# A change to a kernel

A Trainium2 kernel in raw Bass. Each change is traced through the code before it is run; then its result is given, and at the end why.

## The inputs

From the reference program:

~~~python
kernel_name = 'mk_gps_d1_gnn_r8_6ba634'
~~~

The reference program's inputs, by name, type and shape:

~~~text
x: float32 [6250, 256]
src: int32 [200000]
dst: int32 [200000]
L0_gnn_W_l: float32 [256, 256]
L0_gnn_b_l: float32 [256]
L0_gnn_W_r: float32 [256, 256]
L0_gnn_W_ln: float32 [256, 256]
L0_mix_w_qkv: float32 [256, 768]
L0_mix_b_qkv: float32 [768]
L0_mix_kln_g: float32 [32]
L0_mix_kln_b: float32 [32]
L0_mix_vln_g: float32 [32]
L0_mix_vln_b: float32 [32]
L0_mix_w1: float32 [256, 256]
L0_mix_b1: float32 [256]
L0_mix_w2: float32 [256, 256]
L0_mix_b2: float32 [256]
L0_ffn_Wr: float32 [256, 8]
L0_ffn_W1s: float32 [256, 1024]
L0_ffn_b1s: float32 [1024]
L0_ffn_W2s: float32 [1024, 256]
L0_ffn_b2s: float32 [256]
L0_ffn_W1p: float32 [8, 256, 1024]
L0_ffn_b1p: float32 [8, 1024]
L0_ffn_W2p: float32 [8, 1024, 256]
L0_ffn_b2p: float32 [8, 256]
~~~

## The kernel

This version passes the check below. Parts that the changes do not touch are left out, as marked.

~~~python
import concourse.bass as bass
from concourse import mybir
from contextlib import ExitStack
F32 = mybir.dt.float32
I16 = mybir.dt.int16
I32 = mybir.dt.int32
U32 = mybir.dt.uint32
ALU = mybir.AluOpType
ACT = mybir.ActivationFunctionType
AX = mybir.AxisListType.X
RMAX = bass.bass_isa.ReduceOp.max
IND = bass.IndirectOffsetOnAxis
ds = bass.ds
P = 128
NODES, D = 6250, 256
EDGES = 200000
NT = -(-NODES // P)
NP = NT * P
KD = D // P
U = 6
RING = 4
KT = 7
KI = -(-NT // KT)
NKV = NT
SLOT = ((0, 1), (2, 3), (4, 5), (6,))
assert KI * KT == NT
NI = -(-EDGES // (P * U * RING))
# ... lines 28 to 34 stand in the diff
KF = F // P
E, TOPK = 8, 2
AHEAD = 2
PADROWS = NP + P
AREA = NP + P
SLOTS = E * AREA + P
BOTH = 2 * P
LAG = -(-(E * (BOTH - 1) + 1) // (TOPK * P))
PICK = LAG + 1
FIRST = PICK + 1
TILES = NT - 1
HOLD = TILES - 1
GO = HOLD + 3
# ... lines 48 to 65 left out
Q = U // 2
# ... lines 67 to 69 left out
class Plan:
    def __init__(self, eng, **parts):
        self.eng, self.parts = eng, parts
        self.n, self.p, self.q, self.i, self.now, self.touched = (
            eng.alloc_register(n) for n in ("step", "tile", "second", "singles", "now", "touched"))
        self.last_pair, self.open, self.single = (eng.alloc_register(n) for n in ("last_pair", "open", "single"))
        for r, v in ((self.n, 0), (self.p, 0), (self.q, 1), (self.i, 0),
                     (self.last_pair, GO - 1), (self.open, OPEN), (self.single, SINGLE)):
            eng.reg_mov(r, v)
        self.until = {}
        for name, spans in parts.items():
            self.until[name] = eng.alloc_register(f"until_{name}")
            eng.reg_mov(self.until[name], spans[0][1] if spans[0][0] == 0 else 0)
    def look(self, touched):
        self.eng.reg_mov(self.touched, touched)
        self.eng.reg_mov(self.now, BLANK)
        with self.eng.If_lt(self.n, self.touched):
            self.eng.reg_mov(self.now, self.n)
    def rest(self):
        return self.eng.Fori(self.eng.snap(self.n, min_val=0, max_val=TOTAL), TOTAL)
    def left(self):
        self.eng.reg_mov(self.now, self.n)
# ... lines 92 to 98 left out
    def tile(self):
        return self.eng.snap(self.p, min_val=0, max_val=NT - 1)
    def behind(self):
        return self.eng.snap(self.q, min_val=1, max_val=NT)
    def part(self):
        return self.eng.snap(self.i, min_val=0, max_val=STEPS // EACH - 1)
    def start(self, marks):
        for name, spans in self.parts.items():
            for at, end in spans:
                if at in marks:
                    with self.eng.If_eq(self.n, at):
                        self.eng.reg_mov(self.until[name], end)
    def advance(self):
# ... lines 112 to 119 left out
        with eng.If_lt(self.last_pair, self.n):
            self.start((GO, CLOSE))
            with eng.If_eq(self.n, BLANK):
                eng.reg_mov(self.n, OPEN)
# ... lines 124 to 135 left out
class Word:
    def __init__(self, eng, row, most, name="word"):
        self.eng, self.row, self.most = eng, row, most
        self.word = eng.alloc_register(name)
    def look_up(self, it):
        self.eng.reg_mov(self.word, self.eng.value_load(self.row[:, ds(NI - it, 1)], min_val=0, max_val=self.most))
    def now(self):
        return self.eng.snap(self.word, min_val=0, max_val=self.most)
class Own:
    def __init__(self, eng, sem, ready):
        self.eng, self.sem, self.ready = eng, sem, ready
        self.done = eng.alloc_register("own_done")
        eng.reg_mov(self.done, 0)
# ... lines 149 to 160 left out
def gps_layer(nc, x, idx, dst, wl, bl, wr, wln, wkv, bkv, wq, bq, kvg, kvb, w1, b1, w2, b2, wrt,
# ... lines 162 to 164 left out
    with ctx:
        def sb(name, shape, dt=F32):
            return ctx.enter_context(nc.sbuf_tensor(name, shape, dt))
# ... lines 168 to 203 left out
        region = sb("region", [P, NT * D + RING * U * RW])
        x_s = region[:, 0:NT * D].rearrange("p (t d) -> p t d", d=D)
        ring = [region[:, NT * D + b * U * RW:][:, 0:U * RW].rearrange("p (u d) -> p u d", d=RW) for b in range(RING)]
        at = 0
        w1p_s, w2p_s = [], []
        for h in range(2):
            w1p_s.append(region[:, at:at + KD * F].rearrange("p (k f) -> p k f", f=F))
            w2p_s.append(region[:, at + KD * F:at + 2 * KD * F].rearrange("p (j d) -> p j d", d=D))
            at += 2 * KD * F
        hid2_s = region[:, at:at + 2 * F].rearrange("p (j t) -> p j t", t=BOTH)
        at += 2 * F
        b2p_s = region[:, at:at + E * D].rearrange("p (e d) -> p e d", d=D)
        b1p_s = region[:, at + E * D:at + E * (D + KF)].rearrange("p (e j) -> p e j", j=KF)
        assert at + E * (D + KF) <= NT * D
        late = sb("late", [P, NT * RW])
        agg_s = late[:, :].rearrange("p (t d) -> p t d", d=RW)
        dst_s = sb("dst_s", [P, (NG + 2) * U], I16)
        row_s = sb("row_s", [P, (NG + 2) * U], mybir.dt.uint8)
        node_s = sb("node_s", [P, NG + 2])
# ... lines 223 to 229 stand in the diff
        part_s = sb("part_s", [P, RW])
        NS = NG + 2
        span_s = sb("span_s", [1, 2 * NS], I32)
        word_s = sb("word_s", [1, 3, NI + 1], I32)
        hot_flat = onehot[:, :, :].rearrange("p a b -> p (a b)")
        tile_i = hot_flat[:, 0:2 * NS].bitcast(I32)
        xg_s = [late[:, (1 + h) * RW:][:, 0:RW] for h in range(2)]
        yg_s = [late[:, (3 + k) * RW:][:, 0:D] for k in range(EACH)]
        gb2_s = [late[:, (3 + EACH + h) * RW:][:, 0:D] for h in range(2)]
        tick_s = [late[0:1, (5 + EACH) * RW + h * KF:][:, 0:KF] for h in range(4)]
        pad_s = late[:, (6 + EACH) * RW:(7 + EACH) * RW]
        stok_s = [sb(f"stok_s{k}", [P, 1], I32) for k in range(EACH)]
# ... lines 242 to 246 left out
        stok2_s = sb("stok2_s", [P, 2], I32)
        next2_s = sb("next2_s", [P, 2], I32)
        gate2_s = sb("gate2_s", [P, 2])
        pick_s = sb("pick_s", [1, 2], I32)
        pad_i = sb("pad_i", [1, E], I32)
# ... lines 252 to 256 left out
        dst32_s = flat[:, 0:(NG + 2) * U].bitcast(I32)
        node_i = flat[:, (NG + 2) * U:(NG + 2) * U + NS].bitcast(I32)
        rel_s = flat[:, 0:(NG + 2) * U]
# ... lines 260 to 265 left out
        list_rows = down_flat[0:1, 2 * Q * NS:2 * Q * NS + 4 * NI]
# ... lines 267 to 296 left out
        posi_s = sb("posi_s", [P, TOPK], I32)
# ... lines 298 to 301 left out
        tabi_s = late[0:1, tab_at + 4 * LIST:tab_at + 7 * LIST].bitcast(I32).rearrange("p (a b) -> p a b", b=LIST)
        tab_at += 7 * LIST
        own_up, own_down = [w1p_s[0], w1p_s[1]], [w2p_s[0], w2p_s[1]]
        for h in range(2):
            own_up.append(late[:, tab_at:tab_at + KD * F].rearrange("p (k f) -> p k f", f=F))
            own_down.append(late[:, tab_at + KD * F:tab_at + 2 * KD * F].rearrange("p (j d) -> p j d", d=D))
# ... lines 308 to 312 left out
        nti_s = sb("nti_s", [1, 2, E], I32)
# ... lines 314 to 318 left out
        p_c = pb("p_c", [P, 2, D])
        p_h = [pb(f"p_h{i}", [P, 4, P]) for i in range(2)]
        p_y = pb("p_y", [P, 2, D])
        p_kv = [(p_a[:, :, :].rearrange("p a b -> p (a b)"), p_c[:, :, :].rearrange("p a b -> p (a b)"),
                 p_h[0][:, :, :].rearrange("p a b -> p (a b)"), p_h[1][:, :, :].rearrange("p a b -> p (a b)"))[i % 4]
                for i in range(NT)]
        p_win, p_place = p_agg0[0:QW, 0:RW], p_agg1[:, 0:RW]
        p_mix, p_gnn = (p_a[:, i:i + 2, :].rearrange("p a b -> p (a b)") for i in (0, 2))
        HALF = KF // 2
        up_bank = (p_h[0], p_h[1], p_a)
        h_wide = [up_bank[j // 2 % 3][:, j % 2 * 2:j % 2 * 2 + 2, :].rearrange("p a b -> p (a b)") for j in range(KF)]
        h_one = [p_h[j // HALF][:, j % HALF, :] for j in range(KF)]
        y_bank = (p_y[:, 0, :], p_mix)
# ... lines 332 to 338 stand in the diff
            pick taken rows rin rb dt dtc dh dgl dy dyg dw1 dw2
            bp w1p0 w1p1 w2p0 w2p1 pads tok0 tok1 bias0 bias1 xg0 xg1 yt ytc yh ygl yy yg0 yg1 yg2 yg3 scat
            lu0 lu1 lu2 lu3 ld0 ld1 ld2 ld3 lh lgl ly lacc""".split()
        S = {n: sem(f"s_{n}") for n in names}
        s_row = [sem(f"s_row{b}") for b in range(RING)]
        block = ctx.enter_context(nc.Block())
        def rows(ap, t, n=P):
            return ap[ds(t * n, n), :]
        def at_group(it, b):
# ... lines 348 to 353 stand in the diff
                 (wkv_s[:, :, :], wkv), (bkv_s[:, :], bkv)]
        loads_late = [(triu_s[:, :], triu), (eoff_s[:, :], eoff), (wl_s[:, :, :], wl),
                      (wr_s[:, :, :], wr), (wln_s[:, :, :], wln), (bl_s[:, :], bl),
                      (wq_s[:, :, :], wq), (bq_s[:, :], bq), (kvg_s[:, :], kvg),
                      (kvb_s[:, :], kvb), (w1_s[:, :, :], w1), (b1_s[:, :], b1), (w2_s[:, :, :], w2),
                      (b2_s[:, :], b2), (wrt_s[:, :, :], wrt), (b1s_s[:, :], b1s),
                      (b2s_s[:, :], b2s), (hmask_s[:, :, :], hmask)]
        for i, of in enumerate((kvg, kvb)):
            for r in range(P // HC):
                loads_late.append((kcol_s[r * HC:(r + 1) * HC, i:i + 1], of[0:1, 0:HC].rearrange("o d -> d o")))
        WLATE = 16 * len(loads_late)
        WTS = 16 * len(loads)
        @block.sync
        def _(sp):
            for c in range(NT // XCH):
                sp.dma_start(x_s[:, c * XCH:(c + 1) * XCH, :],
                             x[c * XCH * P:(c + 1) * XCH * P, :].rearrange("(t p) d -> p t d", p=P)
# ... lines 371 to 377 stand in the diff
            sp.dma_start(out[NP:NP + P // 2, :], zero_s[0:P // 2, :]).then_inc(S["ost"], 16)
            sp.wait_ge(S["xnst"], 16 * (NT // XCH))
            for to, of in loads_late:
                sp.dma_start(to, of).then_inc(S["wlate"], 16)
            sp.wait_ge(S["span"], 2)
# ... lines 383 to 388 stand in the diff
            e_r, o_r, picks = (sp.alloc_register(n) for n in ("expert", "first_row", "picks"))
            for r in (e_r, o_r, picks):
                sp.reg_mov(r, 0)
            plan = Plan(sp, first=FIRSTS, second=SECONDS, pick=PICKING)
            def look_up_pick():
                sp.reg_add(picks, picks, 1)
                sp.wait_ge(S["const"], 3)
                sp.wait_ge(S["pick"], picks)
                sp.reg_mov(e_r, sp.value_load(pick_s[0:1, 0:1], min_val=0, max_val=E - 1))
                sp.reg_mov(o_r, sp.value_load(pick_s[0:1, 1:2], min_val=0, max_val=SLOTS - BOTH))
                sp.sem_inc(S["taken"], 1)
            def load_pair():
                e = sp.snap(e_r, min_val=0, max_val=E - 1)
                o = sp.snap(o_r, min_val=0, max_val=SLOTS - BOTH)
                d = sp.snap(picks, min_val=1, max_val=PAIRS)
# ... lines 404 to 407 left out
                sp.dma_start(rows2_s[:, :, :], slot_d[ds(o, BOTH), :].rearrange("(h p) w -> p h w", p=P)
                             ).then_inc(S["rows"], 16)
                sp.wait_ge(S["dh"], d * KF)
                sp.dma_start(w1p_s[0], w1p[ds(e, 1), :, :].squeeze(0).rearrange("(k p) f -> p k f", p=P)
                             ).then_inc(S["dw1"], 16)
                sp.wait_ge(S["dy"], d)
                sp.dma_start(w2p_s[0], w2p[ds(e, 1), :, :].squeeze(0).rearrange("(j p) d -> p j d", p=P)
                             ).then_inc(S["dw2"], 16)
            def node(it):
                p, q = plan.tile(), plan.behind()
                with plan.during("first"):
                    sp.wait_ge(S["x2"], p + 1)
                    sp.dma_start(xr_s[:, :], rows(x, at_tile(p))).then_inc(S["xr"], 16)
                    sp.dma_start(xnr_s[:, :], rows(xn_d, at_tile(p))).then_inc(S["xnr"], 16)
# ... lines 422 to 424 left out
                with plan.during("second"):
                    sp.wait_ge(S["o"], q + 1)
                    sp.dma_start(rows(out, q * -1 + NT), o_s[:, :]).then_inc(S["ost"], 16)
                with plan.opening():
                    opening()
            flag, turned = sp.alloc_register("flag"), sp.alloc_register("turned")
            def load_weights(h, s):
                e = sp.value_load(tabi_s[0:1, 0, ds(s, 1)], min_val=0, max_val=E - 1)
                return (lambda: sp.dma_start(w1p_s[1 - h], w1p[ds(e, 1), :, :].squeeze(0).rearrange("(k p) f -> p k f", p=P)
                                             ).then_inc(S[f"w1p{h}"], 16),
                        lambda: sp.dma_start(w2p_s[1 - h], w2p[ds(e, 1), :, :].squeeze(0).rearrange("(j p) d -> p j d", p=P)
                                             ).then_inc(S[f"w2p{h}"], 16))
            def load_rows(h, s):
                o = sp.value_load(tabi_s[0:1, 1, ds(s, 1)], min_val=0, max_val=SLOTS - P)
                sp.dma_start(xg_s[h], slot_d[ds(o, P), :]).then_inc(S[f"xg{h}"], 16)
# ... lines 440 to 445 left out
            def opening():
                sp.wait_ge(S["padi"], 1)
                for e in range(E):
                    o = sp.value_load(pad_i[0:1, e:e + 1], min_val=0, max_val=SLOTS - P)
                    sp.dma_start(slot_d[ds(o, P), :], pad_s).then_inc(S["pads"], 16)
# ... lines 451 to 468 left out
            def single(i, k):
                h = k % 2
                s, n = i * EACH + k, i * (EACH // 2) + k // 2
                o = sp.value_load(tabi_s[0:1, 1, ds(s + AHEAD, 1)], min_val=0, max_val=SLOTS - P)
                same = sp.value_load(tabi_s[0:1, 2, ds(s + AHEAD, 1)], min_val=0, max_val=1)
                sp.reg_mov(turned, sp.snap(s + 1))
# ... lines 475 to 477 left out
                sp.dma_start(xg_s[h], slot_d[ds(o, P), :]).then_inc(S[f"xg{h}"], 16)
                sp.reg_mov(flag, same)
# ... lines 480 to 488 left out
                    sp.wait_ge(S["yy"], s + 1)
                    sp.dma_start(tick_s[2 + h], w1p[0, 0:1, 0:KF]).then_inc(S[f"w2p{h}"], 16)
            def step(it):
                with plan.singles():
                    i = plan.part()
                    for k in range(EACH):
                        single(i, k)
                with sp.Else():
                    node(it)
            sp.wait_ge(S["c1"], 1)
            word = Word(sp, word_s[0:1, 0, :], WIDE * (TOTAL + 1) - 1)
            word.look_up(KI)
# ... lines 501 to 506 stand in the diff
                with plan.left():
                    step(None)
                    plan.advance()
            for h in range(2):
                sp.wait_ge(S[f"w1p{h}"], 16 * (STEPS // 2 + 1))
                sp.wait_ge(S[f"w2p{h}"], 16 * (STEPS // 2 + 1))
                sp.wait_ge(S[f"xg{h}"], 16 * (STEPS // 2 + 1))
            sp.wait_ge(S["yh"], STEPS * KF + HALF)
            sp.wait_ge(S["yy"], STEPS)
            for e in (2, 3):
                for load in own_weights(e):
                    load()
# ... lines 519 to 528 left out
        def _(pool):
            nc.gpsimd.memset(ones_s[:, :], 1.0).then_inc(S["const"], 1)
            nc.gpsimd.memset(eps_s[:, :], EPS)
            nc.gpsimd.memset(zero_s[:, :], 0.0).then_inc(S["const"], 1)
            for b in range(PADG):
                nc.gpsimd.memset(ring[b][:, :, 0:D], 0.0)
            for b in range(RING):
                last = nc.gpsimd.memset(ring[b][:, :, D:RW], 1.0)
            last.then_inc(S["const"], 1)
            pool.wait_ge(S["const"], 3)
            for i in (2, 3):
                pool.dma_start(out[NP + i * P // 4:NP + (i + 1) * P // 4, :], zero_s[0:P // 4, :]
                               ).then_inc(S["scat"], 16)
                pool.dma_start(slot_d[SLOTS - P + i:SLOTS - P + i + 1, 0:D], zero_s[0:1, :]).then_inc(S["sc"], 16)
            pool.wait_ge(S["ext"], 1)
            nc.gpsimd.partition_all_reduce(extr_s[:, :], ext_s[:, :], P, RMAX).then_inc(S["extr"], 1)
# ... lines 545 to 550 stand in the diff
                pool.wait_ge(S["pass_"], group)
                for u in range(U):
                    pool.indirect_dma_start(
                        out=ring[b][:, u, 0:D], out_offset=None, in_=xn_d,
                        in_offset=IND(ap=idx_s[:, b, u:u + 1], axis=0)).then_inc(s_row[b], 16)
                pool.reg_add(group, group, 1)
            for b in range(PADG, RING):
                gather_edges(b)
            with pool.Fori(1, KI) as it:
                for b in range(RING):
                    gather_edges(b)
            spread = pool.alloc_register("spread")
            def scatter_slots():
# ... lines 564 to 569 left out
            def add_pair(h):
                pool.wait_ge(S["const"], 3)
                pool.wait_ge(S["dyg"], pairs)
                pool.wait_ge(S["scat"], added)
# ... lines 574 to 576 left out
            def add_single(k):
                pool.wait_ge(S["const"], 3)
                pool.wait_ge(S[f"yg{k}"], units)
                pool.wait_ge(S["scat"], added)
# ... lines 581 to 583 left out
                pool.reg_add(added, added, 16)
            def step(gather):
                for b in range(RING):
# ... lines 587 to 593 left out
                    if b == 2:
                        with plan.during("spread"):
                            scatter_slots()
                        with plan.during("add"):
                            add_pair(1)
                            pool.reg_add(added, added, 32)
# ... lines 600 to 604 left out
            pool.reg_mov(spread, 1)
            pool.wait_ge(S["span"], 2)
            word = Word(pool, word_s[0:1, 0, :], WIDE * (TOTAL + 1) - 1)
            word.look_up(KI)
            pairs, units, added, stored = (pool.alloc_register(n) for n in ("pairs", "units", "added", "stored"))
            pool.reg_mov(pairs, 1)
            pool.reg_mov(units, 2)
            pool.reg_mov(added, 32)
            pool.reg_mov(stored, 16 * (FIRST - 2))
            plan = Plan(pool, first=FIRSTS, second=SECONDS, add=ADDING, spread=SPREADING)
            with pool.Fori(KI, NI) as it:
                plan.look(word.now() >> RING)
# ... lines 617 to 631 left out
        def _(act):
# ... lines 633 to 677 left out
            for n in ("tc", "relu", "g1"):
                act.sem_inc(S[n], 1)
            act.sem_inc(S["gl"], KF)
            act.sem_inc(S["xfp"], 1)
            pairs = act.alloc_register("pairs")
            act.reg_mov(pairs, 0)
            plan = Plan(act, first=FIRSTS, second=SECONDS, pair=PAIRING, pick=PICKING)
            def pair(at, between):
                act.reg_add(pairs, pairs, 1)
                k = act.snap(pairs, min_val=1, max_val=PAIRS)
                act.wait_ge(S["rb"], k)
                for j in range(KF):
                    if j == at:
# ... lines 691 to 695 left out
            def copy_pair():
                act.wait_ge(S["dt"], act.snap(pairs, min_val=0, max_val=PAIRS - 1) + 2)
# ... lines 698 to 779 left out
            def step(it):
                with plan.singles():
                    if it is not None:
                        word.look_up(it + 1)
                    i = plan.part()
# ... lines 785 to 792 left out
            word.look_up(KI)
            with act.Fori(KI, NI) as it:
                plan.look(word.now() >> RING)
# ... lines 796 to 814 left out
        def _(dve):
            V = nc.vector
            own = Own(dve, S["own_dve"], (S["const"], 3))
            for n in ("x2", "o", "pos", "pay", "rin", "taken", "dyg", "yg0", "yg1", "yg2", "yg3"):
                dve.sem_inc(S[n], 1)
            def layer_norm(c):
# ... lines 821 to 827 left out
                V.tensor_scalar(ve_s[:, 0:XCH], mv_s[:, :, 1:2].squeeze(2), EPS, None, ALU.add).then_inc(S["ve"], 1)
                dve.wait_ge(S["sd"], c + 1)
                own.step(V.reciprocal(rs_s[:, 0:XCH], sd_s[:, 0:XCH]))
                V.scalar_tensor_tensor(out=nb_s[:, :], in0=mv_s[:, :, 0:1].squeeze(2), scalar=-1.0, in1=rs_s[:, 0:XCH],
                                       op0=ALU.mult, op1=ALU.mult).then_inc(S["nrm"], 1)
                for j in range(BY_ACT, XCH):
                    xj = x_s[:, c * XCH + j, :]
                    i = V.tensor_scalar(xj, xj, mv_s[:, j, 0:1], rs_s[:, j:j + 1], ALU.subtract, ALU.mult)
                i.then_inc(S["xn"], 1)
            by_group = dst_s[:, :].rearrange("p (g u) -> p g u", u=U)
            paired = by_group.rearrange("p g (j r) -> p g j r", r=2)
            def extents():
                dve.wait_ge(S["dstin"], 16)
                def pads_first(to):
                    V.tensor_copy(to[:, 0:2 * U], dst32_s[:, NG * U:])
                    return V.tensor_copy(to[:, 2 * U:], dst32_s[:, 0:NG * U])
                own.step(pads_first(dst_s))
                most, least = (ext_s[:, i * Q * NS:(i + 1) * Q * NS].rearrange("p (g j) -> p g j", j=Q) for i in range(2))
                for to, op in ((most, ALU.max), (least, ALU.min)):
# ... lines 847 to 854 stand in the diff
                    extents()
            dve.wait_ge(S["wts"], WTS)
            dve.wait_ge(S["extr"], 1)
            most, neg = (extr_s[:, i * Q * NS:(i + 1) * Q * NS].rearrange("p (g j) -> p g j", j=Q) for i in range(2))
            V.tensor_reduce(gmax_s, most, AX, ALU.max)
            V.tensor_reduce(gneg_s, neg, AX, ALU.max)
            own.step(V.tensor_tensor(span4_s, most, neg, ALU.add))
            V.tensor_copy(tile_i[:, 0:NS], gmax_s)
            V.tensor_scalar(tile_i[:, NS:], gneg_s, -1.0, None, ALU.mult)
            own.step(V.tensor_reduce(wide_s, span4_s, AX, ALU.max))
            V.tensor_scalar(span_s[0:1, :], tile_i[0:1, :], 7, None, ALU.arith_shift_right).then_inc(S["span"], 1)
            dve.sem_inc(S["added"], 1)
            dve.sem_inc(S["part"], 1)
# ... lines 868 to 872 left out
            touch, other, word, spare_s = (list_rows[:, i * NI:(i + 1) * NI] for i in range(4))
            def group_of(row, b):
                return row[0:1, RING + 1 - b:][:, 0:RING * (NI - 1) + 1:RING]
            wide_f = wide_s[0:1, :]
            dve.wait_ge(S["span"], 1)
            own.step(V.tensor_reduce(touch, span_s[0:1, 2:NS].rearrange("p (i b) -> p i b", b=RING), AX, ALU.max))
            n = 1
            while n < NI:
                V.tensor_tensor(other[:, n:NI], touch[:, n:NI], touch[:, 0:NI - n], ALU.max)
# ... lines 882 to 888 left out
            def pack(row, total, spare, terms):
                terms = [(group_of(source, b + shift), float(first * base ** b))
                         for source, shift, first, base in terms for b in range(RING)]
                for i, (part, factor) in enumerate(terms):
                    to = word_s[:, row, 1:] if i == len(terms) - 1 else spare
                    own.step(V.scalar_tensor_tensor(out=to, in0=part, scalar=factor, in1=total,
# ... lines 895 to 914 left out
            for j in range(Q):
                q = slice(j * WIN, (j + 1) * WIN)
                last = V.tensor_scalar(node_i[q, 0:NS], neg[q, :, j:j + 1].squeeze(2), -1.0, rcol_s[q, :],
# ... lines 918 to 921 left out
            dve.sem_inc(S["rel"], 1)
            xq = dve.alloc_register("extra_dve")
            dve.reg_mov(xq, 1)
            dve.wait_ge(S["span"], 2)
            dve.wait_ge(S["aggz"], 1)
            def hot(g, t):
                return V.scalar_tensor_tensor(out=onehot[:, :, :],
                                              in0=dst_s[:, ds(g * U, U)].unsqueeze(2).to_broadcast([P, U, P]),
                                              scalar=tcol_s[:, ds(t, 1)],
                                              in1=iota_s[:, :].unsqueeze(1).to_broadcast([P, U, P]),
                                              op0=ALU.subtract, op1=ALU.is_equal)
            def window(g, b):
                V.tensor_tensor(winhot[:, b % 2, :, :], row_s[:, ds(g * U, U)].unsqueeze(2).to_broadcast([P, U, WIN]),
                                iota_s[:, 0:WIN].unsqueeze(1).to_broadcast([P, U, WIN]), ALU.is_equal)
                V.tensor_scalar(placehot[0:QW, b % 2, :], iota_s[0:QW, :], node_s[0:QW, ds(g, 1)], None, ALU.is_equal
                                ).then_inc(S["oneh"], 1)
            def add(t):
                a = agg_s[:, ds(t, 1), :]
                return V.tensor_tensor(a, a, p_place.unsqueeze(1), ALU.add)
            wide = dve.alloc_register("wide_dve")
            several = [dve.alloc_register(f"several{i}") for i in range(2)]
            last_r = dve.alloc_register("last_tile")
            word = Word(dve, word_s[0:1, 1, :], SEVERAL * (TOTAL + 1) - 1)
            tiles = Word(dve, word_s[0:1, 2, :], 64 ** RING - 1, "last_tiles")
# ... lines 946 to 948 left out
            def begin(it):
                bits = word.now()
                return it, bits >> (2 * RING), bits, tiles.now(), [dve.snap(last_r, min_val=0, max_val=NT - 1)]
            def extra(g, hi):
                lo = dve.value_load(span_s[0:1, ds(g + NS, 1)], min_val=0, max_val=NT - 1)
                with dve.Fori(lo, dve.snap(hi + 1)) as t:
                    t = dve.snap(t, min_val=0, max_val=NT - 1)
                    hot(g, t).then_inc(S["xoneh"], 1)
                    dve.wait_ge(S["const"], 3)
                    dve.wait_ge(S["xpass"], xq)
                    own.step(add(t))
                    dve.reg_add(xq, xq, 1)
            def state(edges, b):
                it, _, bits, tiles, last = edges
                dve.reg_mov(several[b % 2], (bits >> (RING + b - 1)) & 1)
                last.append(dve.snap((tiles >> (6 * (b - 1))) & 63).with_bounds(min_val=0, max_val=NT - 1))
                if b == RING:
                    dve.reg_mov(last_r, last[b])
            def narrow(edges, b):
                window(at_group(edges[0], b), b)
            def prepare_rest(edges, b):
                g = at_group(edges[0], b)
                dve.reg_mov(wide, (edges[2] >> (b - 1)) & 1)
                with dve.If_eq(wide, 1):
                    extra(g, edges[4][b])
            def keep_part(edges, b):
# ... lines 975 to 982 stand in the diff
                mixed = at_group(it, b)
                def ready():
                    dve.wait_ge(S["const"], 3)
                    dve.wait_ge(S["placed"], g + 1)
                    dve.wait_ge(S["added"], g + 1)
                with dve.If_eq(several[b % 2], 0):
                    ready()
                    add(last[b]).then_inc(S["added"], 1)
                with dve.Else():
                    ready()
                    a = agg_s[:, ds(last[b], 1), :].squeeze(1)
                    V.scalar_tensor_tensor(out=a, in0=p_place, scalar=upper_s[:, ds(mixed, 1)], in1=a,
                                           op0=ALU.mult, op1=ALU.add)
                    own.step(V.tensor_scalar(lower_s[:, 0:1], upper_s[:, ds(mixed, 1)], -1.0, 1.0, ALU.mult, ALU.add))
                    t = dve.snap(last[b] - 1).with_bounds(min_val=0, max_val=NT - 1)
                    a = agg_s[:, ds(t, 1), :].squeeze(1)
                    V.scalar_tensor_tensor(out=a, in0=p_place, scalar=lower_s[:, 0:1], in1=a,
                                           op0=ALU.mult, op1=ALU.add).then_inc(S["added"], 1)
# ... lines 1001 to 1025 left out
            hi = dve.value_load(span_s[0:1, start:start + 1], min_val=0, max_val=NT - 1)
            dve.reg_mov(last_r, hi)
            extra(start, hi)
            dve.reg_mov(several[0], 0)
# ... lines 1030 to 1032 left out
            def kv_iteration(it):
                edges = begin(it)
                state(edges, 1)
                for b in range(RING):
                    keep_part(edges, b)
                    next_rows(it + 1, b)
                    for j in SLOT[b]:
                        m = KT * it + j
                        if m:
                            scale(m - 1)
                        squares(m)
                        if j == SLOT[b][0]:
                            finish(edges, b)
                            if b == RING - 2:
                                look_up(it + 1)
                            if b < RING - 1:
# ... lines 1049 to 1054 stand in the diff
            scale(NT - 1)
            own.step(V.tensor_scalar(base_s[:, :], iota_s[:, 0:E], float(AREA), None, ALU.mult))
            pend, best, onef, cur, rows_f, was = (pickf_s[:, i, :] for i in range(6))
            own.step(V.tensor_copy(cur, base_s[0:1, :]), True)
            pairs, picks, e_next, e_now = (dve.alloc_register(n) for n in ("pairs", "picks", "expert_next", "expert_now"))
            for r, v in ((pairs, 0), (picks, 0), (e_next, 0), (e_now, 0)):
                dve.reg_mov(r, v)
            plan = Plan(dve, first=FIRSTS, second=SECONDS, pair=PAIRING, pick=PICKING)
            def pair_in():
                dve.reg_add(pairs, pairs, 1)
                dve.reg_mov(e_now, e_next)
                k = dve.snap(pairs, min_val=1, max_val=PAIRS)
                dve.wait_ge(S["const"], 3)
                dve.wait_ge(S["rows"], 16 * k)
                dve.wait_ge(S["dyg"], k)
                V.tensor_copy(next2_s[:, :], rows2_s[:, :, D:D + 1].squeeze(2).bitcast(I32))
                own.step(V.tensor_copy(gate2_s[:, :], rows2_s[:, :, D + 1:RW].squeeze(2)))
                dve.sem_inc(S["rin"], 1)
            def next_bias():
                e = dve.snap(e_next, min_val=0, max_val=E - 1)
                dve.wait_ge(S["const"], 3)
                dve.wait_ge(S["bp"], 32)
                V.tensor_copy(b1_h[0][:, :], b1p_s[:, ds(e, 1), :].squeeze(1)).then_inc(S["rb"], 1)
            def pick():
                dve.reg_add(picks, picks, 1)
                k = dve.snap(picks, min_val=1, max_val=PAIRS)
# ... lines 1081 to 1092 left out
                dve.sem_inc(S["pick"], 1)
                dve.reg_mov(e_next, dve.value_load(pick_s[0:1, 0:1], min_val=0, max_val=E - 1))
            def pair_out():
                k = dve.snap(pairs, min_val=1, max_val=PAIRS)
                e = dve.snap(e_now, min_val=0, max_val=E - 1)
# ... lines 1098 to 1101 left out
                for h in range(2):
                    i = V.tensor_tensor(yg2_s[:, h, :], p_y[:, h, :], b2p_s[:, ds(e, 1), :].squeeze(1), ALU.add)
# ... lines 1104 to 1117 left out
            dve.sem_inc(S["kvc"], 1)
# ... lines 1119 to 1141 left out
            at = p_t[:, :, :].rearrange("p (c a) b -> p c (a b)", c=KD)
            dve.wait_ge(S["at"], 1)
            for c, a in enumerate((mean_s, t1_s)):
                o = 1 - c
                last = V.tensor_copy(a[:, o * P:(o + 1) * P], at[:, c, o * P:(o + 1) * P])
                last = V.tensor_tensor(a[:, c * P:(c + 1) * P], at[:, c, c * P:(c + 1) * P], id_s[:, :], ALU.add)
# ... lines 1148 to 1151 left out
            def mean(p, edges):
                t = at_tile(p)
                dve.wait_ge(S["added"], NG + 1 if edges is None else RING * edges[0] + 1)
                own.step(V.tensor_scalar(c_s[:, 0:1], agg_s[:, ds(t, 1), D:D + 1].squeeze(1), 1.0, None, ALU.max))
                own.step(V.reciprocal(c_s[:, 1:2], c_s[:, 0:1]))
                V.tensor_scalar(mean_s[:, :], agg_s[:, ds(t, 1), 0:D].squeeze(1), c_s[:, 1:2], None, ALU.mult
# ... lines 1158 to 1176 left out
            def payload(p):
# ... lines 1178 to 1182 left out
                V.tensor_scalar(xfp_s[:, :, D:D + 1].squeeze(2).bitcast(I32), tcol_s[:, NT:NT + 1].to_broadcast([P, TOPK]),
                                tcol_s[:, ds(p * -1 + NT, 1)], None, ALU.add)
# ... lines 1185 to 1214 left out
            def padding():
                own.step(V.memset(pad_s, 0.0))
                own.step(V.tensor_scalar(pad_s[:, D:D + 1].bitcast(I32), tcol_s[:, NT:NT + 1], float(NP), None, ALU.add))
                V.tensor_copy(pad_i[:, :], base_s[0:1, :]).then_inc(S["padi"], 1)
            def tables():
# ... lines 1220 to 1237 left out
                expert, before, row = (tabf_s[:, i, :] for i in range(3))
# ... lines 1239 to 1241 left out
                own.step(V.scalar_tensor_tensor(out=row, in0=before, scalar=float(P), in1=row, op0=ALU.mult, op1=ALU.add))
                own.step(V.tensor_scalar(row, row, cur[:, 0:1], -float(SLOTS - P), ALU.add, ALU.add))
                own.step(V.tensor_scalar(before, step_no, last[:, E - 1:E], None, ALU.is_lt))
                own.step(V.tensor_tensor(row, row, before, ALU.mult))
                V.tensor_scalar(tabi_s[:, 1, :], row, float(SLOTS - P), None, ALU.add).then_inc(S["tab"], 1)
            def rows_in(h, s, n, free, count):
# ... lines 1248 to 1250 left out
                e = dve.value_load(tabi_s[0:1, 0, ds(s, 1)], min_val=0, max_val=E - 1)
                own.step(V.tensor_copy(gate_s[h][:, :], xg_s[h][:, D + 1:RW]), True)
                own.step(V.tensor_scalar(gb2_s[h], b2p_s[:, ds(e, 1), :].squeeze(1), gate_s[h][:, :], None, ALU.mult),
                         True)
                V.tensor_copy(b1_h[h][:, :], b1p_s[:, ds(e, 1), :].squeeze(1)).then_inc(S[f"bias{h}"], 1)
# ... lines 1256 to 1261 left out
            def single(k):
                i, h = plan.part(), k % 2
# ... lines 1264 to 1267 left out
                V.tensor_copy(stok_s[k][:, :], xg_s[h][:, D:D + 1].bitcast(I32)).then_inc(S[f"tok{h}"], 1)
# ... lines 1269 to 1313 left out
            def iteration(edges):
# ... lines 1315 to 1324 left out
                next_rows(edges[0] + 1, 1)
# ... lines 1326 to 1332 left out
                next_rows(edges[0] + 1, 2)
                unit(2)
                finish(edges, 2)
                look_up(edges[0] + 1)
                state(edges, 4)
                narrow(edges, 4)
                prepare_rest(edges, 3)
                keep_part(edges, 3)
                next_rows(edges[0] + 1, 3)
                unit(3)
                finish(edges, 3)
                narrow(edges, RING + 1)
                prepare_rest(edges, 4)
                finish_node()
# ... lines 1347 to 1358 stand in the diff
            with plan.rest():
                with plan.left():
                    late_step()
                    plan.advance()
            mean(TILES, None)
            gnn_mix(TILES)
            normalise(TILES)
            choose(NT)
            dve.wait_ge(S["ex"], NT + 1)
            own.step(V.tensor_scalar(rv_s[:, 4:5], rv_s[:, 1:2], 1.0, None, ALU.add))
            own.step(V.reciprocal(rv_s[:, 5:6], rv_s[:, 4:5]))
            own.step(V.tensor_tensor(rv_s[:, 4:5], rv_s[:, 5:6], rv_s[:, 1:2], ALU.mult))
# ... lines 1371 to 1389 left out
        def _(pe):
            mm = nc.tensor.matmul
            pe.sem_inc(S["pass_"], RING)
# ... lines 1393 to 1395 left out
            xq = pe.alloc_register("extra_pe")
            pe.reg_mov(xq, 1)
            wide = pe.alloc_register("wide_pe")
            def sums(b):
                for u in range(U):
                    m = mm(p_place, onehot[:, u, :], ring[b][:, u, :], start=u == 0, stop=u == U - 1)
# ... lines 1402 to 1410 left out
            def begin(it):
                bits = word.now()
                return it, bits >> RING, bits
            def aggregate(edges, b):
                it, _, bits = edges
                g = RING * it + b
                pe.reg_mov(wide, (bits >> b) & 1)
                if not isinstance(it, int) or rounds(it, b):
                    pe.wait_ge(s_row[b], 16 * U * rounds(it, b))
                with pe.If_eq(wide, 1):
                    hi = pe.value_load(span_s[0:1, ds(at_group(it, b), 1)], min_val=0, max_val=NT - 1)
                    lo = pe.value_load(span_s[0:1, ds(at_group(it, b) + NS, 1)], min_val=0, max_val=NT - 1)
                    with pe.Fori(lo, pe.snap(hi + 1)):
                        pe.wait_ge(S["const"], 3)
                        pe.wait_ge(S["added"], g + 1)
                        pe.wait_ge(S["xoneh"], xq)
                        sums(b).then_inc(S["xpass"], 1)
                        pe.reg_add(xq, xq, 1)
                pe.wait_ge(S["oneh"], g + 1)
                pe.wait_ge(S["part"], g + 1)
                window_sums(b).then_inc(S["pass_"], 1)
                if b == 0:
                    word.look_up(it + 1)
            def place(edges, b):
                g = RING * edges[0] + b
                pe.wait_ge(S["part"], g + 2)
                pe.wait_ge(S["added"], g + 1)
                mm(p_place, placehot[0:QW, b % 2, :], part_s[0:QW, :], start=True, stop=True).then_inc(S["placed"], 1)
            def transpose(to, of):
                return nc.tensor.transpose(to, of, id_s[:, :])
# ... lines 1441 to 1465 left out
            def kv_iteration(it):
                edges = begin(it)
                for b in range(RING):
# ... lines 1469 to 1482 left out
            for it in range(KI):
# ... lines 1484 to 1497 left out
            m.then_inc(S["at"], 1)
# ... lines 1499 to 1502 left out
            at = (mean_s, t1_s)
            for c in range(KD):
                for k in range(KD):
                    mm(p_h[0][:, 2 * c:2 * c + 2, :].rearrange("p a b -> p (a b)"), at[k][:, c * P:(c + 1) * P], w1_s[:, k, :],
# ... lines 1507 to 1513 left out
            for n in ("mix2", "y", "dt", "dy"):
                pe.sem_inc(S[n], 1)
            pe.sem_inc(S["h"], KF)
            pe.sem_inc(S["dh"], KF)
            pairs = pe.alloc_register("pairs")
            pe.reg_mov(pairs, 0)
            turned = pe.alloc_register("turned")
            pe.reg_mov(turned, 1)
            plan = Plan(pe, first=FIRSTS, second=SECONDS, pair=PAIRING, pick=PICKING)
            pe.wait_ge(S["c1"], 1)
            pe.wait_ge(S["wup"], 32)
# ... lines 1525 to 1580 left out
            def pair_no():
                return pe.snap(pairs, min_val=0, max_val=PAIRS - 1)
            def pair_rows():
                t = pe.snap(turned, min_val=1, max_val=NT)
                pe.wait_ge(S["rows"], 16 * pair_no() + 16)
# ... lines 1586 to 1619 left out
            def node(edges):
# ... lines 1621 to 1668 left out
                with plan.during("second"):
                    pe.wait_ge(S["o"], q)
                    pe.wait_ge(S["dyg"], pe.snap(pairs, min_val=0, max_val=PAIRS) + 1)
# ... lines 1672 to 1729 left out
            def step(edges):
                with plan.singles():
                    i = plan.part()
# ... lines 1733 to 1743 left out
            with pe.Fori(KI, NI) as it:
# ... lines 1745 to 1775 left out
            for m in range(E + 1):
                for j in range(HALF, KF):
                    own_up_product(m, j)
                if m == 0:
                    pe.wait_ge(S["added"], NG + 1)
# ... lines 1781 to 1792 left out
_CONSTS = ["ident", "triu", "valid", "iota", "tcol", "eoff", "hmask", "slot0"]
def kernel(**inputs):
    import numpy as np
    import concourse.bacc as bacc
    from concourse.bass_utils import run_bass_kernel_spmd as run
    v = {k: np.asarray(a) for k, a in inputs.items()}
    def by_rows(w):
        return w.reshape(w.shape[0] // P, P, -1).transpose(1, 0, 2)
    def column(b):
        return b.reshape(-1, P).T
    def wide(b):
        return np.broadcast_to(b.reshape(1, -1), (P, b.size))
    qkv = v["L0_mix_w_qkv"].reshape(D, HEADS, 3, HC)
# ... lines 1806 to 1812 stand in the diff
    slot0 = np.zeros((SLOTS, 2), np.int32)
# ... lines 1814 to 1820 stand in the diff
        "wkv": by_rows(np.concatenate([qkv[:, :, 1].reshape(D, D), qkv[:, :, 2].reshape(D, D)], 1)),
        "bkv": np.concatenate([bqkv[:, 1].reshape(1, D), bqkv[:, 2].reshape(1, D)], 1),
        "wq": by_rows(qkv[:, :, 0].reshape(D, D).T), "bq": column(bqkv[:, 0].reshape(D)),
        "kvg": wide(np.concatenate([v["L0_mix_kln_g"], v["L0_mix_vln_g"]])),
        "kvb": wide(np.concatenate([v["L0_mix_kln_b"], v["L0_mix_vln_b"]])),
        "w1": by_rows(v["L0_mix_w1"]), "b1": column(v["L0_mix_b1"]),
        "w2": by_rows(v["L0_mix_w2"]), "b2": wide(v["L0_mix_b2"]),
        "wrt": by_rows(v["L0_ffn_Wr"]),
        "w1s": by_rows(v["L0_ffn_W1s"]), "b1s": column(v["L0_ffn_b1s"]),
        "w2s": by_rows(v["L0_ffn_W2s"]), "b2s": wide(v["L0_ffn_b2s"]),
        "w1p": v["L0_ffn_W1p"], "b1p": v["L0_ffn_b1p"].reshape(E, KF, P).transpose(0, 2, 1),
        "w2p": v["L0_ffn_W2p"], "b2p": v["L0_ffn_b2p"],
        "ident": np.eye(P, dtype=np.float32),
        "triu": np.triu(np.ones((P, P), np.float32), 1),
        "valid": (np.arange(NKV * P).reshape(NKV, P).T < NODES).astype(np.float32),
        "iota": np.broadcast_to(np.arange(P, dtype=np.float32), (P, P)),
        "tcol": np.concatenate([np.broadcast_to(P * np.arange(NT, dtype=np.float32), (P, NT)),
                                np.arange(P, dtype=np.float32)[:, None]], 1),
        "eoff": np.broadcast_to(NP * np.arange(E, dtype=np.float32), (P, E)),
        "hmask": by_rows(np.kron(np.eye(HEADS, dtype=np.float32), np.ones((HC, HC), np.float32))),
# ... lines 1841 to 1844 left out
    for name in ["x", "idx", "dst"] + _WEIGHTS + _CONSTS:
        arr = np.ascontiguousarray(a[name])
# ... lines 1847 to 1852 left out
~~~

## The check

Each version is built for the chip and then run in the instruction-level simulator with its race detector on. The run must end, and the outputs must be finite and agree with the reference within bounds. A version can fail by a data race, a semaphore race, a deadlock, NaN or inf, wrong values, a read of memory that it has not written, or a refusal by the build. The simulator fills memory that was never written with NaN and refuses most reads of bytes that still belong to an earlier tile. The race detector takes semaphore waits and drains, with what follows from them, as order. Queue order serves between TensorE's matmuls and transposes, except in the row-tile case below; on another engine it does not order a compute instruction's write after an earlier compute instruction's read, whatever the distance. It also counts as data races, when nothing orders them, two engines on one PSUM bank and 32-partition quadrant, reads included; two matmuls from different row tiles of one tiling mode into one bank and quadrant; and two Pool instructions in which different Q7 cores both read or both write the same 16 partitions, the cores being counted from each operand's start partition. A wait on an engine's compute instruction covers its earlier compute instructions. Most reads of SBUF or PSUM bytes last written under another tensor's name are refused, padding included.

## Change 1, to the kernel above

~~~diff
--- before.py
+++ after.py
@@ -28,7 +28,7 @@
 NG = NI * RING
 PADG = (NG * U * P - EDGES) // (U * P)
 assert PADG < RING
-TURN = RING * U
+SHELF = 8
 HEADS, HC = 8, 32
 NH2 = 2 * HEADS
 F = 1024
@@ -223,7 +223,7 @@
         upper_s = sb("upper_s", [P, NG + 2])
         lower_s = sb("lower_s", [P, 2])
         idx_s = sb("idx_s", [P, RING, U], I32)
-        list_s = sb("list_s", [P, (NI + 2) * TURN], I16)
+        lists_s = sb("lists_s", [P, SHELF * RING, U], I32)
         onehot = sb("onehot", [P, U, P])
         winhot = sb("winhot", [P, 2, U, WIN])
         placehot = sb("placehot", [P, 2, P])
@@ -332,7 +332,7 @@
         own_bank = (p_y[:, 0, :], p_agg1[:, 0:D])
         WIDE, SEVERAL = 2 ** RING, 4 ** RING
         names = """wts wlate const dstin xin0 xin1 xin2 xin3 xin4 xin5 xin6 xn nrm xna xnst aggz ext extr span own_dve
-            idxin idx oneh pass_ part placed added xoneh xpass rel wup
+            idxin lists idx oneh pass_ part placed added xoneh xpass rel wup
             wk wkc kvt kvtc proj kvn sq ssq ve sd kvp kvs kvc kvcs kvm at atc bqk bqc m1 c1
             xr xnr mean tm tc sage mix1 relu g1 mix2 x2 ve2 sd2 xf xfp txf xfc lg h gl y o ost
             mx ex sel cnt pos pay sc padi tab
@@ -348,6 +348,14 @@
             return it * -RING + (RING * NI + 1 - b)
         def rounds(it, b):
             return it if b < PADG else it + 1
+        def shelf_of(it):
+            return (it * -1 + (NI - 1 + SHELF)) & (SHELF - 1)
+        SPANS = [[1, 1]]
+        for it in range(2, SHELF):
+            if shelf_of(it) + 1 == shelf_of(it - 1):
+                SPANS[-1][1] = it
+            else:
+                SPANS.append([it, it])
         def at_tile(p):
             return p * -1 + (NT - 1)
         loads = [(id_s[:, :], ident), (valid_s[:, :], valid), (iota_s[:, :], iota), (tcol_s[:, :], tcol),
@@ -371,7 +379,27 @@
                              ).then_inc(S[f"xin{c}"], 16)
                 if c == EXT_AT:
                     sp.dma_start(dst32_s, dst).then_inc(S["dstin"], 16)
-            sp.dma_start(list_s[:, :], idx).then_inc(S["idxin"], 16)
+            def first_lists():
+                for b in range(RING):
+                    sp.dma_start(idx_s[:, b, :], idx[RING * NI - 1 - b:RING * NI - b, :, :].squeeze(0)
+                                 ).then_inc(S["idxin"], 16)
+                for near, far in SPANS:
+                    rows, to = NI - 1 - far, shelf_of(far)
+                    n = RING * (far - near + 1)
+                    sp.dma_start(lists_s[:, RING * to:RING * to + n, :], idx[RING * rows:RING * rows + n, :, :].rearrange("g p u -> p g u")
+                                 ).then_inc(S["lists"], 16)
+            row_r, shelf_r = sp.alloc_register("list_rows"), sp.alloc_register("shelf")
+            def next_lists(it):
+                rev = it * -1 + (NI - 1)
+                sp.reg_mov(shelf_r, sp.snap((rev & (SHELF - 1)) * RING))
+                ahead = it * -1 + (NI - 1 - SHELF)
+                sp.reg_mov(row_r, sp.snap((ahead - ((ahead + 63) >> 6) * ahead) * RING))
+                sp.wait_ge(S["idx"], it * RING + (RING + 1))
+                sp.wait_ge(S["lists"], it * 16 + 16 * len(SPANS))
+                sp.dma_start(lists_s[:, ds(sp.snap(shelf_r, min_val=0, max_val=(SHELF - 1) * RING), RING), :],
+                             idx[ds(sp.snap(row_r, min_val=0, max_val=RING * (NI - 1)), RING), :, :].rearrange("g p u -> p g u")
+                             ).then_inc(S["lists"], 16)
+            first_lists()
             for to, of in loads:
                 sp.dma_start(to, of).then_inc(S["wts"], 16)
             sp.wait_ge(S["const"], 3)
@@ -383,6 +411,8 @@
             sp.wait_ge(S["rel"], 1)
             sp.dma_start(w1s_s[:, :, :], w1s).then_inc(S["wup"], 16)
             sp.dma_start(w2s_s[:, :, :], w2s).then_inc(S["wup"], 16)
+            with sp.Fori(0, KI) as it:
+                next_lists(it)
             sp.wait_ge(S["kvt"], NT)
             sp.dma_start(b1p_s, b1p.rearrange("e p j -> p e j")).then_inc(S["bp"], 16)
             sp.dma_start(b2p_s, b2p.unsqueeze(0).to_broadcast([P, E, D])).then_inc(S["bp"], 16)
@@ -501,6 +531,7 @@
             with sp.Fori(KI, NI) as it:
                 plan.look(word.now() >> RING)
                 word.look_up(it + 1)
+                next_lists(it)
                 step(it)
                 plan.after()
             with plan.rest():
@@ -545,6 +576,8 @@
             pool.wait_ge(S["xnst"], 16 * (NT // XCH))
             group = pool.alloc_register("group")
             pool.reg_mov(group, 2 + PADG)
+            pool.sem_inc(S["idx"], RING + 1)
+            pool.wait_ge(S["idxin"], 16 * RING)
             def gather_edges(b):
                 pool.wait_ge(S["const"], 3)
                 pool.wait_ge(S["idx"], group)
@@ -847,8 +880,6 @@
                     last = V.tensor_reduce(to, paired, AX, op)
                 own.step(last)
                 V.tensor_scalar(ext_s[:, Q * NS:], ext_s[:, Q * NS:], -1.0, None, ALU.mult).then_inc(S["ext"], 1)
-            dve.wait_ge(S["idxin"], 16)
-            V.tensor_copy(idx_s[:, :, :].rearrange("p b u -> p (b u)"), list_s[:, 0:TURN]).then_inc(S["idx"], RING + 1)
             for c in range(NT // XCH):
                 layer_norm(c)
                 if c == EXT_AT:
@@ -975,8 +1006,12 @@
                 dve.wait_ge(S["const"], 3)
                 dve.wait_ge(S["pass_"], RING * edges[0] + b + RING + 1)
                 V.tensor_copy(part_s[0:QW, :], p_win).then_inc(S["part"], 1)
-            def next_rows(at, b):
-                V.tensor_copy(idx_s[:, b, :], list_s[:, ds(at * TURN + b * U, U)]).then_inc(S["idx"], 1)
+            def next_rows(it, b):
+                if isinstance(it, int):
+                    at = shelf_of(it) * RING
+                else:
+                    at = dve.snap(shelf_of(it) * RING).with_bounds(min_val=0, max_val=(SHELF - 1) * RING)
+                V.tensor_copy(idx_s[:, b, :], lists_s[:, ds(at + (RING - 1 - b), 1), :].squeeze(1)).then_inc(S["idx"], 1)
             def finish(edges, b):
                 it, _, bits, tiles, last = edges
                 g = RING * it + b
@@ -1049,6 +1084,7 @@
                                 state(edges, b + 2)
                             narrow(edges, b + 2)
                     prepare_rest(edges, b + 1)
+            dve.wait_ge(S["lists"], 16 * len(SPANS))
             null_weights()
             for it in range(KI):
                 kv_iteration(it)
@@ -1347,12 +1383,14 @@
                 dve.reg_mov(more, edges[0])
                 with dve.If_lt(more, NI - 1):
                     keep_part(edges, RING)
+                    dve.wait_ge(S["lists"], edges[0] * 16 + 16 * (len(SPANS) + 3 - SHELF))
                     next_rows(edges[0] + 2, 0)
                 pay()
                 plan.after()
             dve.sem_inc(S["ex"], 1)
             more = dve.alloc_register("more")
             keep_part((KI,), 0)
+            dve.wait_ge(S["lists"], 16 * (len(SPANS) + KI + 2 - SHELF))
             next_rows(KI + 1, 0)
             with dve.Fori(KI, NI) as it:
                 iteration(begin(it))
@@ -1806,7 +1844,7 @@
     bqkv = v["L0_mix_b_qkv"].reshape(HEADS, 3, HC)
     x = np.zeros((NP, D), np.float32)
     x[:NODES] = v["x"]
-    src = np.zeros(NG * U * P, np.int16)
+    src = np.zeros((NG + RING) * U * P, np.int32)
     src[:EDGES] = v["src"]
     dst = np.full((NG + 2) * U * P, NP - 1, np.int32)
     dst[:EDGES] = v["dst"]
@@ -1814,7 +1852,7 @@
     slot0[:, 0] = NP + np.arange(SLOTS) % P
     a = {
         "x": x,
-        "idx": np.concatenate([src.reshape(NI, RING, U, P)[::-1, ::-1].reshape(NG * U, P).T, np.zeros((P, 2 * TURN), np.int16)], 1),
+        "idx": src.reshape(NG + RING, U, P).transpose(0, 2, 1),
         "dst": dst.reshape((NG + 2) * U, P).T,
         "wl": by_rows(v["L0_gnn_W_l"].T), "bl": column(v["L0_gnn_b_l"]),
         "wr": by_rows(v["L0_gnn_W_r"].T), "wln": by_rows(v["L0_gnn_W_ln"].T),
~~~

### Trace

1. The hunks, in order.
- TURN goes and SHELF = 8 comes.
- `list_s` (I16, all rows) becomes `lists_s` [P, 32, 6] I32.
- Semaphore `lists` is added.
- `shelf_of` and `SPANS` are added.
- SP: `first_lists` fills `idx_s` and `lists_s`, and `next_lists` refills one shelf from DRAM `idx`.
- SP calls `next_lists` in `Fori(0, KI)` and in `Fori(KI, NI)`.
- Pool increments `idx` by RING + 1 and waits for `idxin` 64.
- DVE loses its `idxin` wait and its first copy into `idx_s`.
- `next_rows` reads a shelf.
- DVE gains three `lists` waits.
- Host: `src` becomes int32 with 4 extra groups, and `idx` becomes [group, P, U].

2. Constants. NT = 49, KI = 7, NI = ceil(200000/3072) = 66, NG = 264. PADG = 2752 // 768 = 3. Space: `list_s` took 68*24*2 = 3264 bytes per partition and `lists_s` takes 32*6*4 = 768, so the total shrinks.

3. Do the shelves and spans agree? `shelf_of(it)` is (73 - it) & 7, giving 1, 0, 7, 6, 5, 4, 3, 2 for it = 0..7, and 1 for it = 8. SPANS is therefore [[1,1],[2,7]]. Span one puts idx[256:260] in slots 0..3. Span two has rows = 58 and to = 2, so idx[232:256] goes to slots 8..31. Iteration 1 must use group 263 - 4 - b = 259 - b. `next_rows` reads slot 0 + 3 - b, which is group 259 - b. Iteration 7 reads slots 8..11, groups 232..235, also correct. Iteration 0 goes directly to `idx_s[:, b, :]` from row 263 - b. Shelf 1 is unloaded until `next_lists(0)`. The host layout [g, P, U] matches the old column meaning. This part agrees.

4. Are the dtypes and shapes legal? The DMAs copy I32 to I32 without a cast, so HWDGE may carry them. Partitions are dim 0 on the SBUF side. The largest has 128*24 = 3072 short runs, well under 65,535 per engine. `V.tensor_copy` moves I32 to I32 in SBUF, and indices below 6250 are exact.

5. Are the `lists` counts enough? Iteration it + 2 is loaded by `next_lists(it - 6)`, which brings the count to 16*(2 + it - 5) = 16*(it - 3). DVE waits for it*16 + 16*(2 + 3 - 8), the same value. Before the loop, `next_rows(8, 0)` needs 48, and 16*(2 + 7 + 2 - 8) = 48. Each `next_lists` first waits for 16*it + 32, so only one refill is in flight and the count cannot be filled early. That closes the read after write.

6. Can a refill overwrite a shelf before it is read? `next_lists(it)` waits for `idx` 4*it + 5. Pool supplies 5, and the four reads of iteration 1 bring it to 9, which is the wait for it = 1. For it = 65 the wait is 265 = 5 + 260, reached after 65 iterations of four. DVE makes the reads of iteration `it` during it - 1, so SP's wait forms no visible cycle.

7. What orders the initial `idx_s` writes? Only Pool waits for `idxin` 64. For b = 0 in iteration 0, `rounds(0, 0)` is 0, so PE waits for no gather. DVE's `keep_part` needs `pass_` 5, and then `next_rows(1, 0)` writes `idx_s[:, 0, :]`. DVE has waited for `lists` 32, which belongs to later SP DMAs. The Trainium skill's DMA page says completion is not FIFO per issuing engine. No printed path puts Pool's `sem_inc(S["idx"], 5)` before that DVE increment. Lines 868 to 872 and 1001 to 1025, which might hold another wait, are left out. This is a possible data race (or semaphore race).

8. Which DRAM rows does `next_lists` read? The lines are `ahead = it * -1 + (NI - 1 - SHELF)` and `(ahead - ((ahead + 63) >> 6) * ahead) * RING`.
- it = 0: ahead = 57, (120 >> 6) = 1, and 57 - 57 = 0, so the row is 0. Iteration 8 needs groups 228..231, starting at row 228.
- it = 30: ahead = 27, 90 >> 6 = 1, row 0. Row 108 is needed.
- it = 56: ahead = 1, 64 >> 6 = 1, row 0. Row 4 is needed.
- it = 57: ahead = 0, row 0, which is right for iteration 65.
- it = 58: ahead = -1, 62 >> 6 = 0, and -1 - 0 = -1, so the row is -4.
- it = 65: ahead = -8, 55 >> 6 = 0, row -32.
The product alone would be the clamp at zero. Subtracting it from `ahead` leaves zero where `ahead` is positive and the negative value where it is not.

9. Do those values matter? Iterations 8 to 64 gather sources of groups 0..3 while `dst_s` keeps the right destinations. The indices are valid node numbers, so the sums are finite, but the neighbour means are wrong for most edges. Nothing downstream restores them.

10. Is the negative row reached? `with sp.Fori(KI, NI)` calls `next_lists(it)` for 7..65 unconditionally, so it = 58 issues a DMA from `idx[ds(-4, 4)]`. The declared bound is `min_val=0, max_val=RING * (NI - 1)`, and -4 breaks it. `snap` states a range and does not clamp. The four extra groups are appended at 264..267, not before row 0. The source begins 4*128*6*4 = 12288 bytes before the tensor. Its destination shelf would not be used for a real gather, but the read itself is issued on every schedule.

11. Weighing. The refill address is fully printed and wrong on every schedule. It first gives wrong source rows, then leaves the DRAM tensor at it = 58. Wrong values show only when outputs are compared after the run, while the access below row 0 stops the run earlier. The `idx_s` ordering of step 7 is a serious rival that could be reported first. The forecast is a failure by an out-of-bounds access, with a data race next and wrong values after that.

Verdict before the run: it reads memory that it has not written, or goes out of bounds (chance of passing: 4 in 100).

### Result

The version read memory that it had not written, or went out of bounds.

~~~text
OOBError: RegAP byte_offset=4294955008 out of bounds for memref in_idx with byte size max_offset=823296
~~~

## Trying a fix

Step 8 found this fault. 4294955008 is 2^32 - 12288, the -12288-byte offset of row -4 that `next_lists` computes at it = 58. The `in_idx` size, 823296, is 268 groups of 3072 bytes. The product alone must be the row.

~~~diff
--- before.py
+++ after.py
@@ -394,5 +394,5 @@
                 sp.reg_mov(shelf_r, sp.snap((rev & (SHELF - 1)) * RING))
                 ahead = it * -1 + (NI - 1 - SHELF)
-                sp.reg_mov(row_r, sp.snap((ahead - ((ahead + 63) >> 6) * ahead) * RING))
+                sp.reg_mov(row_r, sp.snap((((ahead + 63) >> 6) * ahead) * RING))
                 sp.wait_ge(S["idx"], it * RING + (RING + 1))
                 sp.wait_ge(S["lists"], it * 16 + 16 * len(SPANS))
~~~

The factor is 1 for `ahead` 57 to 1 and 0 for 0 to -8, so the rows run 228, 224, down to 4, then stay 0. Every `next_lists` read is then in bounds, and iterations 8 to 65 get their own groups. No space or count changes. The main risk is step 7: Pool's `idx` increment has no printed order before DVE's `next_rows(1, 0)`. Chance of passing: 60 in 100.

The patched version passed the check.

The run confirms that every `next_lists` read now stays inside `idx` and that the outputs agree; it was not run on a chip. The patch cures the fault: the product alone is the row, so it also supplies the right groups to iterations 8 to 64. It adds no wait and gives up no part of the change. The race feared from step 7 was not reported.

## Why change 1 failed

The deciding rule comes from the message: a register offset must lie inside the tensor. The bounds given to `snap` state a range and do not move the value into it, so the expression itself has to stop at row 0.

Before the change no row of the DRAM tensor `idx` was computed at run time. One DMA loaded all of `list_s`, and reads past the last iteration fell in the zero blocks at its end.

A chip would be harmed: by the code, iterations 8 to 64 gather the wrong sources. What the reads below `idx` would do on a chip was not run.

The trace in hindsight. The forecast was right. Steps 8 and 10 decided it.

Step 6 is false in "DVE makes the reads of iteration `it` during it - 1". For b = 0, `next_rows(edges[0] + 2, 0)` reads two iterations ahead in the main loop. The counts 9 and 265 still hold, since the four reads of each iteration keep their order.

Step 7 left the order of the first `idxin` writes open. The patched version keeps that `idxin` arrangement and passed, so the checker raised no fault there. Step 10's remark that the shelf "would not be used for a real gather" rests on left-out Pool lines. The wrong rows of step 9 are absent from the patched version; their effect on outputs was not run.

To carry over. When a static list is replaced by DMA refills at a register-computed row, evaluate the address expression for a positive, zero and negative argument, and do not take the bounds given to `snap` for a clamp.
